# A change to a kernel

A Trainium2 kernel in raw Bass for eight cores. Each change is traced through the code before it is run; then its result is given, and at the end why.

## The inputs

The reference program's inputs, by name, type and shape, before any split over the cores:

~~~text
L0_attn_x: float32 [1, 2048, 256]
L0_attn_w_qkv: float32 [256, 768]
L0_attn_w_o: float32 [256, 256]
L0_ffn_ln_w: float32 [256]
L0_ffn_ff_ln_w: float32 [256]
L0_ffn_wq: float32 [256, 2048]
L0_ffn_wk: float32 [256, 512]
L0_ffn_wv: float32 [256, 512]
L0_ffn_wo: float32 [2048, 256]
L0_ffn_gate_w: float32 [256, 8]
L0_ffn_w1: float32 [8, 256, 896]
L0_ffn_w3: float32 [8, 256, 896]
L0_ffn_w2: float32 [8, 896, 256]
~~~

## The kernel

This version passes the check below. Parts that the changes do not touch are left out, as marked.

~~~python
from contextlib import ExitStack
import concourse.bass as bass
import numpy as np
from concourse import mybir
F32 = mybir.dt.float32
F32R = mybir.dt.float32r
BF16 = mybir.dt.bfloat16
ALU = mybir.AluOpType
ACT = mybir.ActivationFunctionType
AX = mybir.AxisListType
NCORES = 8
P = 128
T = 2048
D = 256
DK = D // P
NT = T // P
CH = 512
NC = T // CH
TPC = CH // P
EPS = 1e-5
NEG = -1e38
OWN = T // NCORES
OWN_B = P // NCORES
OT = OWN // P
HA, HDA = 16, 16
SCALE_A = 1.0 / float(np.sqrt(HDA))
FA = HDA // 2
HB, KVB, HDB = 16, 4, 128
SCALE_B = 1.0 / float(np.sqrt(HDB))
# ... lines 30 to 32 left out
SPAN = T // NJ
# ... lines 34 to 47 left out
class Core:
    def __init__(self, nc, stack):
        self.nc, self.stack = nc, stack
    def sem(self, name):
        return self.stack.enter_context(self.nc.semaphore(name))
    def keep(self, name, shape, dt=F32):
        return self.stack.enter_context(self.nc.sbuf_tensor(name, shape, dt))
def memory(nc, stack):
    def sb(name, shape, dt=F32):
        return stack.enter_context(nc.sbuf_tensor(name, shape, dt))
    def ps(name, shape):
        return stack.enter_context(nc.psum_tensor(name, shape, F32))
# ... lines 60 to 62 left out
def three_products(nc, out, w_hi, w_lo, x_hi, x_lo, first, last):
    nc.tensor.matmul(out, w_hi, x_hi, start=first, stop=False, skip_group_check=True)
    nc.tensor.matmul(out, w_lo, x_hi, start=False, stop=False, skip_group_check=True)
    return nc.tensor.matmul(out, w_hi, x_lo, start=False, stop=last, skip_group_check=True)
def moments(nc, chain, core, tiles, src):
    for t in range(tiles):
        last = nc.vector.bn_stats(core.stats[:, t, :], src(t))
    chain.link(last)
    for t in range(tiles):
        last = nc.vector.bn_aggr(core.mv[:, t, :], core.stats[:, t, :])
# ... lines 73 to 77 left out
def rms_norm_root(nc, chain, core, tiles, src, rooted, answer):
# ... lines 79 to 81 left out
    chain.link(nc.vector.tensor_tensor(ms, ms, core.mv[:, 0:tiles, 1:2], ALU.add))
# ... lines 83 to 88 left out
GROUPS = [(i, g) for i in range(NC) for g in range(NG)]
# ... lines 90 to 96 left out
NQR = 4
NSB = 3
NRB = 4
# ... lines 100 to 103 left out
PIECES = [(n, st, t, c, hh) for n, (i, g) in enumerate(GROUPS) for st in range(2) for t in range(TPC) for c in range(i + 1)
          for hh in range(2)]
KINDS = (1, 0)
RING_STEPS = ("piece", "maxima", "outputs", "rows", "rotate", "project")
def piece_width(i, t, c):
    return CH if c < i else (t + 1) * P
# ... lines 110 to 120 left out
class AttentionOrder:
    SWITCH = {("R", "C"): 0.2, ("C", "R"): 0.2, ("R", "F"): 0.15, ("F", "R"): 0.17, ("F", "C"): 0.1, ("C", "F"): 0.1}
    LANDS, FREES, SLACK, BEHIND, MAXIMA, QUERIES, EARLY = 0.27, 0.18, 0.15, 2, 4.2, 4.5, 0.7
    def __init__(self):
# ... lines 125 to 127 left out
        self.steps += [("queries", n) for n in range(NQR)]
# ... lines 129 to 131 left out
        self.freed = [0.0] * NRB
        self.use = 0
        self.exped, self.valued, self.copied, self.bounded, self.loaded = [], [], {}, {}, {}
        self.asked = {n: 0.0 for n in range(NQR)}
# ... lines 136 to 143 left out
    def start(self, ready, mode, half=0):
        if mode == "R" and self.mode == "R":
            return max(self.now, ready, self.half[half])
        return max(self.now, ready, *self.half) + self.SWITCH.get((self.mode, mode), 0.0)
    def run(self, start, work, mode, half=0):
        self.mode = mode
        if mode == "R":
            self.half[half] = start + work
            self.now = start
        else:
            self.half = [start + work] * 2
            self.now = start + work
        return start + work
    def take(self, freed):
        self.freed[self.use % NRB] = freed
        self.use += 1
    def bank(self):
        return self.freed[self.use % NRB]
    def step(self):
        tries = []
        if self.piece < len(PIECES):
            n, st, t, c, hh = PIECES[self.piece]
            if n in self.asked and GROUPS[n][0] in self.keys:
                ready = max(self.asked[n], self.keys[GROUPS[n][0]])
                tries.append((self.start(max(self.bank(), ready), "R", hh), "piece", self.dve))
# ... lines 169 to 177 left out
        if self.score < GH * len(UNITS_A):
            u, h = divmod(self.score, GH)
            n = UNITS_A[u][0]
            if n in self.loaded and u - NPU < len(self.valued):
                free = self.exped[self.score - NSB] + self.FREES if self.score >= NSB else 0.0
                tries.append((self.start(max(free, self.loaded[n]), "R", h % 2), "score", self.act))
# ... lines 184 to 209 left out
    def do_side(self, start):
        bundle = self.side.pop(0)
        self.side_at += self.gap
        for step in bundle:
            self.steps.append(step)
            if step[0] == "rows":
                end = self.run(self.start(self.bank(), "F"), 0.44, "F")
                self.dve = max(self.dve, end + 0.8) + 0.6
                self.act = max(self.act, end + self.LANDS) + 0.5
                self.take(self.dve + self.FREES)
            elif step[0] == "rotate":
                end = self.run(self.start(self.bank(), "F"), 1.36, "F")
                self.dve = max(self.dve, end + self.LANDS) + 1.25
                self.take(self.dve + self.FREES)
            elif step[0] == "project":
                end = self.run(self.start(self.bank(), "F"), 1.37, "F")
                self.act = max(self.act, end + self.LANDS) + 0.55
                self.take(self.act + self.FREES)
            elif step[0] == "split":
                self.act += 1.0
                self.ask()
            elif step[0] == "keys":
                self.keys[step[1]] = self.now + 10.0
    def ask(self):
        while self.owed and ("split", GROUPS[self.owed[0]][0], 0) in self.steps:
            n = self.owed.pop(0)
            self.steps.append(("queries", n))
            self.asked[n] = max(self.now, *self.half) + self.QUERIES
    def do_piece(self, start):
        n, st, t, c, hh = PIECES[self.piece]
        i = GROUPS[n][0]
        if (st, t, c, hh) == (0, 0, 0, 0):
# ... lines 242 to 248 stand in the diff
        if (st, t, c, hh) == (1, TPC - 1, i, 1):
            self.steps.append(("bound", n))
            self.dve += 0.2
            self.bounded[n] = self.dve
    def do_maxima(self, start):
        n = min(n for n in self.bounded if n not in self.loaded)
        self.steps.append(("maxima", n))
        end = self.run(start, 0.12, "F")
        self.dve = max(self.dve, end + self.LANDS) + 0.5
        self.take(self.dve + self.FREES)
        self.loaded[n] = self.dve + self.MAXIMA
    def turn(self, start=None):
        n = self.turning.pop(0)
        self.steps.append(("outputs", n))
        end = self.run(self.start(max(self.bank(), self.copied[n]), "F"), 0.44, "F")
        self.dve = max(self.dve, end + self.LANDS) + 0.75
        self.take(self.dve + self.FREES)
    def do_score(self, start):
# ... lines 267 to 270 left out
        end = self.run(start, (CH - min(j * P, 2 * P)) / 2400 + 0.017 + (0.15 if kt >= TPC * GROUPS[n][0] else 0.0), "R", h % 2)
        ready = end + self.LANDS
# ... lines 273 to 276 left out
        self.score += 1
        if self.score == GH * FIRST_UNIT[n + 1] and n + NQR < NGR:
            self.owed.append(n + NQR)
            self.ask()
    def do_values(self, start):
        u = len(self.valued)
        n, kt = UNITS_A[u]
        j = max(0, kt - TPC * GROUPS[n][0])
        self.steps.append(("values", u))
        end = self.run(start, 4 * (CH - j * P) / 2400 + 0.03, "C")
        self.valued.append(end + 0.17)
        if u + 1 == FIRST_UNIT[n + 1]:
            self.steps.append(("copy", n))
# ... lines 290 to 301 stand in the diff
        Q = sb("Q_a", [P, NQR, 2, CH], F32R)
        p = sb("p_a", [P, NPU, GH, CH])
# ... lines 304 to 309 stand in the diff
        xn = sb("fr_xn", [P, TPC, D])
        hT_hi = sb("fr_hT_hi", [P, DK, CH], F32R)
        hT_lo = sb("fr_hT_lo", [P, DK, CH], F32R)
        w_hi = sb("fr_w_hi", [P, DK, W], F32R)
        w_lo = sb("fr_w_lo", [P, DK, W], F32R)
        cos = sb("fr_cos", [P, CH])
        sin = sb("fr_sin", [P, CH])
        turn = sb("fr_turn", [P, 4, CH])
        r = sb("fr_r", [P, 2, CH])
        r_hi = sb("fr_r_hi", [P, 2, CH], F32R)
        r_lo = sb("fr_r_lo", [P, 2, CH], F32R)
        stats = sb("fr_stats", [P, NT, 6])
        mv = sb("fr_mv", [P, NT, 2])
# ... lines 323 to 325 left out
        ring = psum("ring_aa", [P, NRB, CH])
# ... lines 327 to 329 left out
        ident_loaded, const_loaded, w_loaded = (core.sem(f"fr_{n}_loaded") for n in ("ident", "const", "w"))
# ... lines 331 to 336 left out
        ring_filled = [core.sem(f"aa_ring_filled{b}") for b in range(NRB)]
        ring_free = [core.sem(f"aa_ring_free{b}") for b in range(NRB)]
        k_loaded = [core.sem(f"aa_k_loaded{g}") for g in range(NG)]
        q_loaded = [core.sem(f"aa_q_loaded{i}") for i in range(NQR)]
# ... lines 341 to 344 left out
        def bank_of(step):
            return ring[:, at[step] % NRB, :]
        def filled(step):
            return ring_filled[at[step] % NRB]
        def free(step):
            return ring_free[at[step] % NRB]
        def wait_filled(eng, step):
            eng.wait_ge(filled(step), at[step] // NRB + 1)
        def wait_freed(eng, step):
            eng.wait_ge(free(step), at[step] // NRB + 1)
# ... lines 355 to 366 left out
        with nc.Block() as block:
            @block.sync
            def _(sp):
                def tables(c):
# ... lines 371 to 373 left out
                    sp.dma_start(cos[:], cos_in[:, c * CH:(c + 1) * CH]).then_inc(tab_loaded, 16)
                    sp.dma_start(sin[:], sin_in[:, c * CH:(c + 1) * CH]).then_inc(tab_loaded, 16)
                def split(c, kind):
                    m = spread(c, kind)
                    dst = qk_a[kind, :, :, :, :, c * CH:(c + 1) * CH]
                    for part, tile, made in ((0, r_hi, r_high), (1, r_lo, r_low)):
                        sp.wait_ge(made, m + 1)
                        for half in range(2):
                            sp.dma_start(dst[:, part, half, :, :], raw(tile[:, half, :])).then_inc(stored, 16)
                def parts(kind, g, hh, c):
                    rows = qk_a[kind].rearrange("h p a f t -> (p a f) h t")
                    return rows[:, GH * g + hh:GH * g + hh + 3:2, c * CH:(c + 1) * CH]
                def keys(i, g):
                    sp.wait_ge(ones_set, 2 * (i + 1))
                    sp.wait_ge(stored, 64 * (spread(i, 1) + 1))
                    for hh in range(2):
                        src = parts(1, g, hh, i)
                        dst = K[hh * HR:hh * HR + TERMS, 2 * g:2 * g + 2, i * CH:(i + 1) * CH]
                        sp.dma_start(raw(dst[0:HDA]), src[0:HDA]).then_inc(k_loaded[g], 16)
                        sp.dma_start(raw(dst[HDA:TERMS]), src).then_inc(k_loaded[g], 16)
                def queries(n):
                    i, g = GROUPS[n]
                    if n >= NQR:
                        done = GH * FIRST_UNIT[n - NQR + 1]
# ... lines 398 to 400 left out
                    for hh in range(2):
                        src = parts(0, g, hh, i)
                        dst = Q[hh * HR:hh * HR + TERMS, n % NQR, :, :]
                        sp.dma_start(raw(dst[0:2 * HDA]), src).then_inc(q_loaded[n % NQR], 16)
                        sp.dma_start(raw(dst[2 * HDA:TERMS]), src[0:HDA]).then_inc(q_loaded[n % NQR], 16)
                def maxima(n):
                    def rows(part):
                        for hh in range(2):
                            at_row = hh * HR + TERMS + part
                            src = (nmT_hi, nmT_lo)[part][8 * hh:8 * hh + 8, n % 2, :]
                            sp.dma_start(raw(Q[at_row:at_row + 1, n % NQR, :, :]), raw(src)).then_inc(max_loaded[n % 2], 16)
# ... lines 412 to 415 left out
                def load_x(c):
                    sp.dma_start(x[:, c * TPC:(c + 1) * TPC, :], x_in[:, c * TPC:(c + 1) * TPC, :]).then_inc(x_loaded[c], 16)
                load_x(0)
                sp.dma_start(w, wa_in).then_inc(w_loaded, 16)
                sp.dma_start(core.ident[:], ident_in).then_inc(ident_loaded, 16)
# ... lines 421 to 423 left out
                for dst, src in consts:
                    sp.dma_start(dst[:], src).then_inc(const_loaded, 16)
# ... lines 426 to 428 left out
            @block.gpsimd
            def _(pool):
                def ones(c):
# ... lines 432 to 434 left out
                    for hh in range(2):
                        rows = slice(hh * HR + HR // 2, (hh + 1) * HR)
                        nc.gpsimd.memset(raw(K[rows, :, c * CH:(c + 1) * CH]), 1.0).then_inc(ones_set, 1)
                        pool.wait_ge(ones_set, 2 * c + hh + 1)
                def norm(c):
# ... lines 440 to 443 left out
                    for t in range(TPC):
                        n = c * TPC + t
                        last = nc.gpsimd.tensor_scalar(xn[:, t, :], x[:, n, :], rstd[:, n, :], shift[:, n, :], ALU.mult, ALU.add)
                    last.then_inc(normed, 1)
                def add(c, kind):
# ... lines 449 to 452 left out
                    wait(pool, r_low, m)
                    nc.gpsimd.tensor_tensor(r[:, 0, :], turn[:, 0, :], turn[:, 1, :], ALU.subtract).then_inc(summed, 1)
                    nc.gpsimd.tensor_tensor(r[:, 1, :], turn[:, 2, :], turn[:, 3, :], ALU.add).then_inc(summed, 1)
                def split(c, kind):
                    if c:
                        low_part(nc.gpsimd, c, kind)
                nc.gpsimd.memset(V[:, :, :, HDA:VA], 1.0).then_inc(v_ones, 1)
                pool.wait_ge(v_ones, 1)
                for what, *which in steps:
                    if what in ("ones", "norm", "sum", "split"):
                        {"ones": ones, "norm": norm, "sum": add, "split": split}[what](*which)
            @block.tensor
            def _(pe):
# ... lines 466 to 475 stand in the diff
                    pe.wait_ge(normed, c + 1)
                    bank = take(("rows", c, dk))
                    for t in range(TPC):
                        last = nc.tensor.transpose(bank[:, t * P:(t + 1) * P], xn[:, t, dk * P:(dk + 1) * P], core.ident[:])
                    last.then_inc(filled(("rows", c, dk)), 1)
                def rotate(c, kind, half):
                    u = 2 * kind + half
                    for dk in range(DK):
                        wait_freed(pe, ("rows", c, dk))
                    if c == 0:
                        pe.wait_ge(w_low, 1)
                    bank = take(("rotate", c, kind, half))
                    for dk in range(DK):
                        last = three_products(nc, bank, w_hi[:, dk, u * P:(u + 1) * P], w_lo[:, dk, u * P:(u + 1) * P],
                                              hT_hi[:, dk, :], hT_lo[:, dk, :], dk == 0, dk == DK - 1)
                    last.then_inc(filled(("rotate", c, kind, half)), 1)
                def project(c, b):
                    bank = take(("project", c, b))
                    for tt in range(2):
                        s = slice((2 * b + tt) * P, (2 * b + tt + 1) * P)
                        for dk in range(DK):
                            last = three_products(nc, bank[:, tt * D:(tt + 1) * D], hT_hi[:, dk, s], hT_lo[:, dk, s],
                                                  w_hi[:, dk, 2 * D:W], w_lo[:, dk, 2 * D:W], dk == 0, dk == DK - 1)
                    last.then_inc(filled(("project", c, b)), 1)
                def piece(n, st, t, c, hh):
                    i, g = GROUPS[n]
                    step = ("piece", n, st, t, c, hh)
# ... lines 503 to 519 stand in the diff
                    nc.tensor.transpose(bank[0:4 * GH, 0:P], nm[:, n % 2, :], core.ident[:]).then_inc(filled(("maxima", n)), 1)
                def outputs(n):
                    bank = take(("outputs", n))
                    pe.wait_ge(o_copied, n + 1)
                    for t in range(TPC):
                        last = nc.tensor.transpose(bank[:, t * P:(t + 1) * P], oT[:, t * P:(t + 1) * P], core.ident[:])
                    last.then_inc(filled(("outputs", n)), 1)
                def score(u, h):
# ... lines 528 to 533 stand in the diff
                    wait(pe, exped, b + 1 - NSB)
                    s = slice(hh * HR, hh * HR + ROWS)
                    bank = ps[:, b % NSB, :]
# ... lines 537 to 543 stand in the diff
                    if kt == 0:
                        if n == 0:
                            pe.wait_ge(v_ones, 1)
                            pe.wait_ge(po_cleared, 1)
                        if g == 0:
                            for b in range(2):
                                wait_freed(pe, ("project", i, b))
                        wait(pe, o_copied, n)
                    pe.wait_ge(exped, GH * (u + 1))
                    for h in range(GH):
                        last = nc.tensor.matmul(po[h * VW:h * VW + VA, c0:CH], V[:, kt, GH * g + h, :], p[:, u % NPU, h, c0:CH],
                                                start=kt == 0, stop=u + 1 == FIRST_UNIT[n + 1], skip_group_check=True)
                    last.then_inc(valued, 1)
                pe.wait_ge(ident_loaded, 16)
                run = {"rows": rows, "rotate": rotate, "project": project, "piece": piece, "maxima": maxima, "outputs": outputs,
                       "score": score, "values": values}
                for what, *which in steps:
                    if what in run:
                        run[what](*which)
            @block.scalar
            def _(act):
                def root(c0, c1):
                    act.wait_ge(chained, 2 if c0 == 0 else 6)
                    nc.scalar.activation(rstd[:, c0 * TPC:c1 * TPC, :], mv[:, c0 * TPC:c1 * TPC, 1:2], ACT.Sqrt,
# ... lines 568 to 577 left out
                def rows(c, dk):
# ... lines 579 to 581 left out
                    nc.scalar.activation(hT_hi[:, dk, :], bank_of(("rows", c, dk)), ACT.Copy).then_inc(hi_done, 1)
# ... lines 583 to 587 left out
                def project(c, b):
                    wait_filled(act, ("project", c, b))
                    t0 = c * TPC + 2 * b
                    nc.scalar.activation(V[:, t0:t0 + 2, :, 0:HDA],
                                         bank_of(("project", c, b)).rearrange("p (t h d) -> p t h d", t=2, h=HA),
                                         ACT.Copy).then_inc(free(("project", c, b)), 1)
                def score(u, h):
                    n, i, g, kt, _, c0 = unit_of(u)
# ... lines 596 to 599 left out
                    nc.scalar.activation(p[:, u % NPU, h, c0:CH], ps[:, b % NSB, c0:CH], ACT.Exp, scale=SCALE_A).then_inc(exped, 1)
# ... lines 601 to 606 left out
                run = {"stats": root, "norm": norm, "rows": rows, "split": split, "project": project, "score": score, "copy": copy}
                for what, *which in steps:
                    if what in run:
                        run[what](*which)
            @block.vector
            def _(dve):
                chain = Chain(dve, chained)
                def spreads(c0, c1):
                    tiles = range(c0 * TPC, c1 * TPC)
# ... lines 616 to 623 left out
                    s = slice(c0 * TPC, c1 * TPC)
                    dve.wait_ge(rooted, 1 if c0 == 0 else 2)
                    chain.link(nc.vector.reciprocal(rstd[:, s, :], rstd[:, s, :]))
                    chain.link(nc.vector.scalar_tensor_tensor(shift[:, s, :], mv[:, s, 0:1], -1.0, rstd[:, s, :], ALU.mult, ALU.mult))
                    dve.sem_inc(shifted, c1 - c0)
                    if c0 == 0:
                        dve.wait_ge(w_high, 1)
                        nc.vector.tensor_tensor(w_lo[:], w, w_hi[:], ALU.subtract).then_inc(w_low, 1)
                def rows(c, dk):
                    step = ("rows", c, dk)
                    dve.wait_ge(hi_done, c * DK + dk + 1)
                    nc.vector.tensor_tensor(hT_lo[:, dk, :], bank_of(step), hT_hi[:, dk, :], ALU.subtract).then_inc(free(step), 1)
                def rotate(c, kind, half):
                    step = ("rotate", c, kind, half)
                    dve.wait_ge(tab_loaded, 32 * (c + 1))
                    wait(dve, summed, 2 * spread(c, kind))
                    wait_filled(dve, step)
                    bank = bank_of(step)
                    nc.vector.tensor_tensor(turn[:, 2 * half, :], bank, cos[:], ALU.mult)
                    nc.vector.tensor_tensor(turn[:, 3 if half == 0 else 1, :], bank, sin[:], ALU.mult).then_inc(free(step), 1)
                def split(c, kind):
                    if c == 0:
                        low_part(nc.vector, c, kind)
                def piece(n, st, t, c, hh):
# ... lines 648 to 656 stand in the diff
                        dve.wait_ge(ring_free[b], last // NRB + 1)
                    if n >= 2:
                        wait_filled(dve, ("maxima", n - 2))
                    nc.vector.tensor_reduce(nm[:, n % 2, :], mx[:, n % 2, :, 0:GROUPS[n][0] + 1], axis=AX.X, op=ALU.max,
                                            negate=True).then_inc(max_ready, 1)
                def maxima(n):
                    step = ("maxima", n)
                    bank = bank_of(step)[0:4 * GH, 0:P]
                    wait_filled(dve, step)
                    wait(dve, max_loaded[n % 2], n // 2 * 64)
                    nc.vector.tensor_copy(nmT_hi[:, n % 2, :], bank).then_inc(max_hi, 1)
                    dve.wait_ge(max_hi, n + 1)
                    nc.vector.tensor_tensor(nmT_lo[:, n % 2, :], bank, nmT_hi[:, n % 2, :], ALU.subtract).then_inc(free(step), 1)
                def outputs(n):
# ... lines 671 to 675 left out
                    bank = bank_of(step).rearrange("p (t h v) -> p t h v", t=TPC, v=VW)
                    nc.vector.reciprocal(orec[:], bank[:, :, :, HDA:VA]).then_inc(inverted, 1)
                    dve.wait_ge(inverted, n + 1)
                    dst = O_all[:, i * TPC:(i + 1) * TPC, g * GH * HDA:(g + 1) * GH * HDA].rearrange("p t (h d) -> p t h d", h=GH)
                    nc.vector.tensor_tensor(dst, bank[:, :, :, 0:HDA], orec[:].broadcast_to([P, TPC, GH, HDA]),
                                            ALU.mult).then_inc(free(step), 1)
                nc.vector.memset(core.eps[:], EPS).then_inc(set_up, 1)
                nc.vector.memset(po[:], 0.0).then_inc(po_cleared, 1)
                run = {"stats": spreads, "rows": rows, "rotate": rotate, "split": split, "piece": piece, "bound": bound, "maxima": maxima,
                       "outputs": outputs}
                for what, *which in steps:
                    if what in run:
                        run[what](*which)
class OutputRows:
# ... lines 690 to 692 left out
    def __init__(self, core, O_all, x_in, wo_in):
        self.core, self.nc, self.O_all, self.x_in, self.wo_in = core, core.nc, O_all, x_in, wo_in
        rows = core.spare[:, 0:4 * TPC * D].rearrange("p (n t d) -> p n t d", n=4, t=TPC)
        self.x, self.R, self.xn = rows[:, 0:2, :, :], rows[:, 2, :, :], rows[:, 3, :, :]
# ... lines 697 to 711 left out
    def load_x(self, sp, c):
        sp.dma_start(self.x[:, c % 2, :, :], self.x_in[:, c * TPC:(c + 1) * TPC, :]).then_inc(self.x_loaded[c % 2], 16)
    def turn(self, pe, c, tr):
        wait(pe, self.lo, c * DK)
        for dk in range(DK):
            for t in range(TPC):
                last = self.nc.tensor.transpose(tr[:, dk, t * P:(t + 1) * P], self.O_all[:, c * TPC + t, dk * P:(dk + 1) * P], self.core.ident[:])
        last.then_inc(self.turned, 1)
    def project(self, pe, c, py, tiles=range(TPC)):
# ... lines 721 to 740 left out
        core = self.core
# ... lines 742 to 757 left out
    def norms(self, dve, chain, c, py):
        nc, core, shift, R = self.nc, self.core, self.shift, self.R
# ... lines 760 to 771 left out
        for t in range(TPC):
            last = nc.vector.scalar_tensor_tensor(xc(t), y(t), core.rstd[:, t, :], xc(t), ALU.mult, ALU.add)
# ... lines 774 to 778 left out
        for t in range(TPC):
            last = nc.vector.tensor_scalar(R[:, t, :], xc(t), core.mv[:, t, 0:1], core.rstd[:, t, :], ALU.subtract, ALU.mult)
        last.then_inc(self.R_done, 1)
        dve.wait_ge(self.R_done, c + 1)
        moments(nc, chain, core, TPC, lambda t: R[:, t, :])
        mean, ms = core.mv[:, :, 0:1], core.rstd[:]
        chain.link(nc.vector.tensor_tensor(ms, mean, mean, ALU.mult))
        chain.link(nc.vector.tensor_tensor(ms, ms, core.mv[:, :, 1:2], ALU.add))
# ... lines 787 to 790 left out
def rotate_unit(nc, eng, name, u, bufs, sems, tables, dst):
    bank_of, sw, tc, ts = bufs
    bank = bank_of(u)
# ... lines 794 to 809 left out
    elif name == "sum":
# ... lines 811 to 815 left out
        eng.tensor_tensor(dst, *parts, ALU.add).then_inc(rotated, 1)
def stage_middle(core, out_rows, wkv_in, cos_in, sin_in, cos_q_in, sin_q_in, K, V, Q, hq, for_queries):
# ... lines 818 to 820 left out
    with ExitStack() as st:
        sb, psum = memory(nc, st)
        x, R, xn = out_rows.x, out_rows.R, out_rows.xn
        w = K[:, :, T - CH:T]
        out_rows.place(sb, V[:, NT - 1, :].rearrange("p (k d) -> p k d", k=DK))
# ... lines 826 to 834 left out
        py = psum("md_py", [P, 2, CH])
# ... lines 836 to 850 left out
        last = (NC - 2) % 2
# ... lines 852 to 857 left out
        def queries_of(n):
            g, h0 = 2 * n // REP, 2 * n % REP
            return Q[:, g, :, h0:h0 + 2, :].rearrange("p j h r -> p h j r")
# ... lines 861 to 866 left out
        with nc.Block() as block:
            @block.sync
            def _(sp):
                def load_tables(c):
                    sp.dma_start(cos[:, c % 2, :], cos_in[:, c * CH:(c + 1) * CH]).then_inc(tab_loaded[c % 2], 16)
                    sp.dma_start(sin[:, c % 2, :], sin_in[:, c * CH:(c + 1) * CH]).then_inc(tab_loaded[c % 2], 16)
# ... lines 873 to 878 left out
                for c in range(NC):
                    sp.wait_ge(out_rows.R_done, c + 1)
                    sp.wait_ge(x_done, c + 1)
                    for t in range(TPC):
                        b = c * TPC + t
                        r0 = (b * OWN_B) % P
                        for dst, src in ((core.X, x_out[0:OWN_B, t, :]), (core.R, R[0:OWN_B, t, :])):
# ... lines 886 to 898 left out
            @block.tensor
            def _(pe):
# ... lines 901 to 903 left out
                def turn_h(c):
# ... lines 905 to 907 left out
                    for dk in range(DK):
                        for t in range(TPC):
                            last = nc.tensor.transpose(tr[:, dk, t * P:(t + 1) * P], xn[:, t, dk * P:(dk + 1) * P], core.ident[:])
# ... lines 911 to 927 left out
                def queries(n):
# ... lines 929 to 934 left out
                    for h in range(2):
                        h0 = (n % PER_PIECE * 2 + h) * HDB
                        for dk in range(DK):
                            hi, lo = (part[:, dk, h0:h0 + HDB] for part in q_parts[n // PER_PIECE])
# ... lines 939 to 963 left out
            @block.scalar
            def _(act):
                def high_h(c):
                    act.wait_ge(h_turned, c + 1)
                    wait(act, v_done, (c - 1) * TPC)
                    for dk in range(DK):
                        nc.scalar.activation(hT_hi[:, c % 2, dk, :], tr[:, dk, :], ACT.Copy,
                                             scale=core.wcol[:, 0, dk:dk + 1]).then_inc(h_hi, 1)
# ... lines 972 to 978 left out
                def norm_h(c):
                    act.wait_ge(chained, c * LINKS + SCALE_AT)
                    wait(act, h_turned, c)
                    for t in range(TPC):
                        last = nc.scalar.activation(xn[:, t, :], R[:, t, :], ACT.Copy, scale=core.rstd[:, t, :])
# ... lines 984 to 990 left out
                def unit(c, g):
# ... lines 992 to 994 left out
                    nc.scalar.activation(V[:, n, :], pv[:, n % 2, :], ACT.Copy).then_inc(v_out, 1)
# ... lines 996 to 1031 left out
            @block.gpsimd
            def _(pool):
                def shift_x(c):
                    pool.wait_ge(chained, c * LINKS + ADDED_AT)
                    wait(pool, own_stored, c * 2 * TPC * 16)
                    nc.gpsimd.tensor_tensor(x_out[:], x[:, c % 2, :, :], out_rows.shift[:].broadcast_to([P, TPC, D]), ALU.add).then_inc(x_done, 1)
                pool.wait_ge(chained, SCALE_AT)
                nc.gpsimd.tensor_tensor(xn, R, core.rstd[:].broadcast_to([P, TPC, D]), ALU.mult).then_inc(normed, 1)
                low_weights(pool, 1)
                shift_x(0)
                for c in range(NC):
                    pool.wait_ge(tab_loaded[c % 2], 32 * (c // 2 + 1))
                    for g in range(KVB):
                        u = c * KVB + g
                        rotate_unit(nc, pool, "sin", u, bufs, rot, tables(c), None)
                        rotate_unit(nc, nc.gpsimd, "sum", u, bufs, rot, tables(c), K[:, g, c * CH:(c + 1) * CH])
# ... lines 1048 to 1052 left out
            @block.vector
            def _(dve):
# ... lines 1055 to 1057 left out
                def low_h(c):
                    for dk in range(DK):
                        dve.wait_ge(h_hi, c * DK + dk + 1)
                        nc.vector.scalar_tensor_tensor(hT_lo[:, c % 2, dk, :], tr[:, dk, :], core.wcol[:, 0, dk:dk + 1],
# ... lines 1062 to 1116 left out
def stage_attention_b(core, K, V, Q, wob_in, gate_in, tri_in, w_first):
    nc = core.nc
    order, pieces = attention_b_plan()
    UNITS, NP = len(order), len(pieces)
    first = [min(k for k, piece in enumerate(pieces) if piece[0] == n) for n in range(UNITS)]
    end = first[1:] + [NP]
    BANKS, AHEAD, NPB, NPT, NU = 5, 2, 4, 4, 4
    extras = {}
    for g in range(KVB):
        last = end[(g + 1) * NJ - 1] - 1
        for at, what in ((last + 2, ("outputs", g, 0)), (last + 3, ("outputs", g, 1)), (last + 5, ("project", g, 0))):
            extras.setdefault(at, []).append(what)
# ... lines 1129 to 1133 left out
    with ExitStack() as st:
        sb, psum = memory(nc, st)
        p = sb("b_p", [P, NPB, CH])
        pT = sb("b_pT", [P, NPT, CH])
        mx = sb("b_mx", [P, NU, CH // P])
# ... lines 1139 to 1158 left out
        def ends_unit(k):
            return k + 1 in end
# ... lines 1161 to 1166 left out
        with nc.Block() as block:
            @block.sync
# ... lines 1169 to 1179 left out
            @block.tensor
            def _(pe):
                def scores(k):
# ... lines 1183 to 1186 left out
                    last = nc.tensor.matmul(out, Q[:, g, j, :, :].rearrange("p h r -> p (h r)"), K[:, g, k0 * P:(k0 + size) * P],
                                            start=True, stop=not ends_unit(k), skip_group_check=True)
                    if ends_unit(k):
                        last = nc.tensor.matmul(out[:, width(k) - SPAN:], core.identb[:], core.maskb[:], start=False, stop=True,
                                                skip_group_check=True)
# ... lines 1192 to 1201 left out
                def turn(k):
# ... lines 1203 to 1205 left out
                    for i in range(pieces[k][2]):
                        last = nc.tensor.transpose(bank(use)[:, i * P:(i + 1) * P], p[:, k % NPB, i * P:(i + 1) * P], core.ident[:])
                    last.then_inc(turned, 1)
                def values(k):
# ... lines 1210 to 1214 left out
                    for i in range(size):
                        last = nc.tensor.matmul(po[:], pT[:, k % NPT, i * P:(i + 1) * P], V[:, k0 + i, g * HDB:(g + 1) * HDB],
                                                start=k0 + i == 0, stop=ends_unit(k) and i == size - 1, skip_group_check=True)
                    last.then_inc(valued, 1)
                def outputs(g, u):
# ... lines 1220 to 1222 left out
                    for i in range(NJ // OT):
                        last = nc.tensor.transpose(bank(use)[:, i * P:(i + 1) * P], o[:, g % 2, u * NJ // OT + i, :], core.ident[:])
# ... lines 1225 to 1250 left out
            @block.scalar
# ... lines 1252 to 1284 left out
            @block.gpsimd
# ... lines 1286 to 1290 left out
            @block.vector
            def _(dve):
                def maximum(k):
# ... lines 1294 to 1296 left out
                    nc.vector.tensor_reduce(mx[:, u, i:i + 1], ps[:, k % BANKS, 0:width(k)], axis=AX.X, op=ALU.max).then_inc(piece_maxed, 1)
                    if ends_unit(k):
                        dve.wait_ge(piece_maxed, k + 1)
                        nc.vector.tensor_reduce(bias[:, u:u + 1], mx[:, u, 0:i + 1], axis=AX.X, op=ALU.max, negate=True).then_inc(maxed, 1)
                        dve.wait_ge(maxed, n + 1)
                        if n >= NU:
                            dve.wait_ge(exped, end[n - NU])
# ... lines 1304 to 1308 left out
                def output(n):
                    g, j = order[n]
                    u = n % NU
                    dve.wait_ge(exped, end[n])
                    nc.vector.tensor_reduce(rrec[:, u:u + 1], rsum[:, u, 0:end[n] - first[n]], axis=AX.X, op=ALU.add).then_inc(summed, 1)
# ... lines 1314 to 1316 left out
                    dve.wait_ge(valued, end[n])
# ... lines 1318 to 1322 left out
                def add(g):
                    dve.wait_ge(y_done, g + 1)
                    wait(dve, y_out, g)
                    nc.vector.tensor_tensor(core.R[:], core.R[:], bank(("project", g, 0)).rearrange("p (u d) -> p u d", u=OT),
                                            ALU.add).then_inc(y_out, 1)
                for k in range(BANKS):
                    maximum(k)
                for k in range(SLOTS_B + 1):
# ... lines 1331 to 1339 left out
                    for what, g, u in extras.get(k - 1, ()):
                        if what == "project":
                            add(g)
def stage_experts(core, w_in, out):
# ... lines 1344 to 1346 left out
    with ExitStack() as st:
        sb, psum = memory(nc, st)
# ... lines 1349 to 1354 left out
        top, tot = (sb(f"e_{n}", [P, OT, 1]) for n in ("top", "tot"))
# ... lines 1356 to 1362 left out
        py = psum("e_py", [P, 2, OT, CH])
# ... lines 1364 to 1374 left out
        def w13(w, half, dk):
            c0 = (half * DK + dk) * P
            return w[:, c0:c0 + P]
# ... lines 1378 to 1380 left out
        with nc.Block() as block:
            @block.sync
            def _(sp):
# ... lines 1384 to 1388 left out
                sp.dma_start(out, core.X[:]).then_inc(stored, 16)
                sp.wait_ge(stored, 16)
            @block.tensor
            def _(pe):
                pe.wait_ge(normed, 1)
                for dk in range(DK):
                    for t in range(OT):
                        last = nc.tensor.transpose(tr[:, dk, t * P:(t + 1) * P], xn[:, t, dk * P:(dk + 1) * P], core.ident[:])
# ... lines 1397 to 1431 left out
            @block.scalar
            def _(act):
# ... lines 1434 to 1452 left out
                for dk in range(DK):
                    nc.scalar.activation(hT_hi[:, dk, :], tr[:, dk, :], ACT.Copy, scale=core.wcol[:, 1, dk:dk + 1]).then_inc(h_hi, 1)
                act.wait_ge(h_lo, DK)
                for dk in range(DK):
                    nc.scalar.activation(hf[:, dk, :], tr[:, dk, :], ACT.Copy, scale=core.wcol[:, 1, dk:dk + 1]).then_inc(hf_done, 1)
# ... lines 1458 to 1471 left out
            @block.gpsimd
# ... lines 1473 to 1475 left out
            @block.vector
            def _(dve):
                chain = Chain(dve, chained)
                def shift_logits():
# ... lines 1480 to 1482 left out
                    chain.link(nc.vector.tensor_reduce(top[:], logits[:], axis=AX.X, op=ALU.max))
                    nc.vector.tensor_tensor(gates[:], logits[:], top[:].broadcast_to([P, OT, NE]), ALU.subtract).then_inc(shifted, 1)
                def route():
# ... lines 1486 to 1494 left out
                    chain.link(nc.vector.tensor_tensor(gt[:], gt[:], eq[:], ALU.add))
                    chain.link(nc.vector.tensor_reduce(rank[:], gt[:], axis=AX.X, op=ALU.add))
# ... lines 1497 to 1499 left out
                    chain.link(nc.vector.tensor_reduce(tot[:], ex[:], axis=AX.X, op=ALU.add))
# ... lines 1501 to 1509 left out
                def output(e):
                    dve.wait_ge(multiplied, (e + 1) * FT)
                    wait(dve, y_out, OT * e)
                    for t in range(OT):
                        nc.vector.scalar_tensor_tensor(core.R[:, t, :], py[:, e % 2, t, 0:D], gates[:, t, e:e + 1], core.R[:, t, :],
                                                       ALU.mult, ALU.add).then_inc(y_out, 1)
                rms_norm_root(nc, chain, core, OT, lambda t: core.R[:, t, :], rooted, 1)
                for t in range(OT):
                    last = nc.vector.tensor_scalar(xn[:, t, :], core.R[:, t, :], core.rstd[:, t, :], None, ALU.mult)
# ... lines 1519 to 1521 left out
                for dk in range(DK):
                    nc.vector.scalar_tensor_tensor(hT_lo[:, dk, :], tr[:, dk, :], core.wcol[:, 1, dk:dk + 1], hT_hi[:, dk, :],
# ... lines 1524 to 1540 left out
                output(NE - 1)
                dve.wait_ge(y_out, OT * NE)
                layer_norm_root(nc, chain, core, OT, lambda t: core.R[:, t, :], rooted, 2)
                for t in range(OT):
                    last = nc.vector.tensor_scalar(xn[:, t, :], core.R[:, t, :], core.mv[:, t, 0:1], core.rstd[:, t, :], ALU.subtract, ALU.mult)
                chain.link(last)
                nc.vector.tensor_tensor(core.X[:], core.X[:], xn[:], ALU.add).then_inc(normed, 1)
def program(nc, x, ident, identb, pick, mask_q, mask_k, maskb, wcol, cos_a, sin_a, cos_b, sin_b, cos_q, sin_q, wa, woa, wkv, wq, wob,
            gate, tri, w_experts, out):
    with ExitStack() as root:
        core = Core(nc, root)
        qk_a = nc.dram_tensor("qk_a", [2, HA, 2, 2, FA, T], F32, kind="Internal").ap()
        core.X = core.keep("X_own", [P, OT, D])
# ... lines 1554 to 1560 stand in the diff
        core.stats = core.keep("stats", [P, TPC, 6])
        core.mv = core.keep("mv", [P, TPC, 2])
        core.rstd = core.keep("rstd", [P, TPC, 1])
        core.shift = core.keep("shift", [P, TPC, 1])
        core.gate = core.keep("gate", [P, DK, NE])
# ... lines 1566 to 1572 stand in the diff
            O_all = O_then_Q[:].rearrange("p (t d) -> p t d", t=NT)
# ... lines 1574 to 1580 stand in the diff
                sb_q, _ = memory(nc, st_q)
                hq = sb_q("hq_hi", [P, DK, OWN], F32R), sb_q("hq_lo", [P, DK, OWN], F32R)
                weights = query_weights(core, wq, sb_q("md_wq", [P, DK * HB * HDB])[:])
                stage_middle(core, out_rows, wkv, cos_b, sin_b, cos_q, sin_q, K, V, Q, hq, weights)
            stage_attention_b(core, K, V, Q, wob, gate, tri, w_experts[0])
        stage_experts(core, w_experts, out)
def order_in_block(core):
    o = np.arange(P)
    return np.lexsort((o // NCORES, (o - core) % NCORES))
def shape_constants(core):
    f = np.float32
    bf = mybir.dt.np(BF16)
    offset = order_in_block(core)
    pos = (np.arange(NT)[:, None] * P + offset[None, :]).reshape(T).astype(f)
    inv_a = (f(1.0) / np.power(f(10000.0), np.arange(0, HDA, 2, dtype=f) / f(HDA))).astype(f)
    ang_a = (pos[None, :] * inv_a[:, None]).astype(f)
    inv_b = np.power(f(1000000.0), -np.arange(0, HDB, 2, dtype=f) / f(HDB)).astype(f)
    ang_b = (pos[None, :] * inv_b[:, None]).astype(f)
    cos_b = np.concatenate([np.cos(ang_b)] * 2).astype(f)
    sin_b = np.concatenate([-np.sin(ang_b), np.sin(ang_b)]).astype(f)
    own = (np.arange(NT)[:, None] * P + np.arange(OWN_B)[None, :]).reshape(OWN)
    twice = lambda tab: np.ascontiguousarray(np.repeat(tab[:, own][:, None, :], 2, axis=1))
    def by_half(square):
# ... lines 1604 to 1609 stand in the diff
    query = row // OWN_B * P + offset[row % OWN_B]
# ... lines 1611 to 1617 stand in the diff
    def rows(w):
        w = np.asarray(w)
        return np.ascontiguousarray(w.reshape(-1, P, w.shape[-1]).transpose(1, 0, 2))
    wqkv = np.asarray(i["L0_attn_w_qkv"])
    qk = wqkv[:, :2 * D].reshape(D, 2, HA, 2, FA).transpose(0, 1, 3, 2, 4).reshape(D, 2 * D)
    wa = np.concatenate([qk, wqkv[:, 2 * D:]], axis=1)
    def pairs(w, n):
        return np.asarray(w).reshape(D, n, HDB // 2, 2).transpose(0, 1, 3, 2).reshape(D, n * HDB)
    wkv = np.concatenate([pairs(i["L0_ffn_wk"], KVB), np.asarray(i["L0_ffn_wv"])], axis=1)
    w1, w3, w2 = (np.asarray(i[f"L0_ffn_{n}"]) for n in ("w1", "w3", "w2"))
    w13 = np.stack([w1, w3], axis=1).reshape(NE, 2, DK, P, FT, P).transpose(0, 3, 4, 1, 2, 5).reshape(NE, P, FT, 2 * DK * P)
    w_experts = np.concatenate([w13, w2.reshape(NE, FT, P, D).transpose(0, 2, 1, 3)], axis=3)
    wcol = np.stack([np.asarray(i["L0_ffn_ln_w"]), np.asarray(i["L0_ffn_ff_ln_w"])])
    return dict(wcol=np.ascontiguousarray(wcol.reshape(2, DK, P).transpose(2, 0, 1)), wa=rows(wa), woa=rows(i["L0_attn_w_o"]),
                wkv=rows(wkv), wq=rows(pairs(i["L0_ffn_wq"], HB)), wob=rows(i["L0_ffn_wo"]), gate=rows(i["L0_ffn_gate_w"]),
                w_experts=np.ascontiguousarray(w_experts))
def kernel(**inputs):
# ... lines 1635 to 1637 left out
    x = np.asarray(inputs["L0_attn_x"])[0].reshape(NT, P, D)
    in_maps = [{**shared, **shape_constants(c), "x": np.ascontiguousarray(x[:, order_in_block(c), :].transpose(1, 0, 2))}
               for c in range(NCORES)]
    nc = bacc.Bacc("TRN2", target_bir_lowering=False, num_devices=NCORES)
    args = {n: nc.dram_tensor(f"in_{n}", a.shape, mybir.dt.from_np(a.dtype), kind="ExternalInput").ap()
# ... lines 1643 to 1646 left out
    y = np.stack([np.asarray(r.results[c]["out"]) for c in range(NCORES)])
    return y.transpose(2, 1, 0, 3).reshape(1, T, D)
~~~

## The check

Each version is built for the chip and then run in the instruction-level simulator with its race detector on. The run must end, and the outputs must be finite and agree with the reference within bounds. A version can fail by a data race, a semaphore race, a deadlock, NaN or inf, wrong values, a read of memory that it has not written, or a refusal by the build. The simulator fills memory that was never written with NaN and refuses most reads of bytes that still belong to an earlier tile.

## Change 1, to the kernel above

~~~diff
--- before.py
+++ after.py
@@ -242,7 +242,7 @@
             self.next_side()
         self.steps.append(("piece",) + PIECES[self.piece])
         w = piece_width(i, t, c)
-        end = self.run(start, max(w, 2 * P) / 2400 + 0.017 + (0.15 if c == i else 0.0), "R", hh)
+        end = self.run(start, max(w, 2 * P) / 2400 + 0.017, "R", hh)
         self.dve = max(self.dve, end + self.LANDS) + 0.075 + w / 960
         self.take(self.dve + self.FREES)
         self.piece += 1
@@ -290,12 +290,12 @@
             self.act = max(self.act, end + self.LANDS) + 0.55
             self.copied[n] = self.act + self.FREES
             self.turning.append(n)
-def stage_attention_a(core, x_in, wa_in, cos_in, sin_in, ident_in, consts, masks, x, V, O_all, qk_a):
+def stage_attention_a(core, x_in, wa_in, cos_in, sin_in, ident_in, consts, masks, mask_q, x, V, O_all, qk_a):
     nc = core.nc
     W = 3 * D
     steps = attention_a_steps()
     at = {step: r for r, step in enumerate(s for s in steps if s[0] in RING_STEPS)}
-    pick, mask_q, mask_k = masks
+    pick, mask_k = masks
     with ExitStack() as st:
         sb, psum = memory(nc, st)
         K = sb("K_a", [P, NSTACK, T], F32R)
@@ -304,6 +304,7 @@
         oT = sb("oT_a", [P, CH])
         orec = sb("orec_a", [P, TPC, GH, 1])
         mx = sb("mx_a", [P, 2, 4 * GH, NC])
+        masked = sb("masked_a", [P, NRB, CH], BF16)
         nm = sb("nm_a", [P, 2, 4 * GH])
         nmT_hi = sb("nmT_hi_a", [4 * GH, 2, P], F32R)
         nmT_lo = sb("nmT_lo_a", [4 * GH, 2, P], F32R)
@@ -466,10 +467,10 @@
                 def take(step):
                     wait(pe, free(step), at[step] // NRB)
                     return bank_of(step)
-                def hide(block, hh, mask):
+                def hide(block, hh):
                     s = slice(hh * HR, (hh + 1) * HR)
                     for part in range(2):
-                        last = nc.tensor.matmul(block, pick[s, part, :], mask[s, part, :], start=False, stop=part == 1,
+                        last = nc.tensor.matmul(block, pick[s, part, :], mask_k[s, part, :], start=False, stop=part == 1,
                                                 skip_group_check=True)
                     return last
                 def rows(c, dk):
@@ -503,17 +504,12 @@
                     if (st, t, c, hh) == (0, 0, 0, 0):
                         pe.wait_ge(k_loaded[g], 64 * (i + 1))
                         pe.wait_ge(q_loaded[n % NQR], 64 * (n // NQR + 1))
-                        if n == 0:
-                            pe.wait_ge(const_loaded, 16 * len(consts))
                     bank = take(step)
                     w = piece_width(i, t, c)
                     wide = max(w, 2 * P)
                     s = slice(hh * HR, hh * HR + TERMS)
-                    last = nc.tensor.matmul(bank[:, 0:wide], Q[s, n % NQR, st, t * P:(t + 1) * P],
-                                            K[s, 2 * g + st, c * CH:c * CH + wide], start=True, stop=c < i, skip_group_check=True)
-                    if c == i:
-                        last = hide(bank[:, t * P:(t + 1) * P], hh, mask_q)
-                    last.then_inc(filled(step), 1)
+                    nc.tensor.matmul(bank[:, 0:wide], Q[s, n % NQR, st, t * P:(t + 1) * P], K[s, 2 * g + st, c * CH:c * CH + wide],
+                                     start=True, stop=True, skip_group_check=True).then_inc(filled(step), 1)
                 def maxima(n):
                     bank = take(("maxima", n))
                     pe.wait_ge(max_ready, n + 1)
@@ -528,6 +524,8 @@
                     n, i, g, kt, diagonal, c0 = unit_of(u)
                     st, hh = divmod(h, 2)
                     if kt == 0 and st == 0:
+                        if n == 0:
+                            pe.wait_ge(const_loaded, 16 * len(consts))
                         pe.wait_ge(max_loaded[n % 2], (n // 2 + 1) * 64)
                     b = GH * u + h
                     s0 = min(c0, 2 * P)
@@ -537,7 +535,7 @@
                     last = nc.tensor.matmul(bank[:, s0:CH], K[s, 2 * g + st, kt * P:(kt + 1) * P], Q[s, n % NQR, st, s0:CH], start=True,
                                             stop=not diagonal, skip_group_check=True)
                     if diagonal:
-                        last = hide(bank[:, c0:c0 + P], hh, mask_k)
+                        last = hide(bank[:, c0:c0 + P], hh)
                     last.then_inc(scored[b % NSB], 1)
                 def values(u):
                     n, i, g, kt, _, c0 = unit_of(u)
@@ -648,9 +646,15 @@
                     step = ("piece", n, st, t, c, hh)
                     i = GROUPS[n][0]
                     wait_filled(dve, step)
-                    col = (hh * 2 + st) * TPC + t
-                    nc.vector.tensor_reduce(mx[:, n % 2, col, c:c + 1], bank_of(step)[:, 0:piece_width(i, t, c)], axis=AX.X,
-                                            op=ALU.max).then_inc(free(step), 1)
+                    top = mx[:, n % 2, (hh * 2 + st) * TPC + t, c:c + 1]
+                    w = piece_width(i, t, c)
+                    if c < i:
+                        nc.vector.tensor_reduce(top, bank_of(step)[:, 0:w], axis=AX.X, op=ALU.max).then_inc(free(step), 1)
+                        return
+                    if (n, st, t, hh) == (0, 0, 0, 0):
+                        dve.wait_ge(const_loaded, 16 * len(consts))
+                    nc.vector.tensor_tensor_reduce(masked[:, at[step] % NRB, 0:w], bank_of(step)[:, 0:w], mask_q[:, CH - w:CH], 1.0, NEG, ALU.add, ALU.max,
+                                                   top).then_inc(free(step), 1)
                 def bound(n):
                     for b in range(NRB):
                         last = max(at[s] for s in at if s[0] == "piece" and s[1] == n and at[s] % NRB == b)
@@ -1554,7 +1558,8 @@
         core.R = core.keep("R_own", [P, OT, D])
         core.ident = core.keep("ident", [P, P])
         core.identb = core.keep("identb", [P, P], BF16)
-        masks = [core.keep(name, [P, 2, P], BF16) for name in ("pick", "mask_q", "mask_k")]
+        masks = [core.keep(name, [P, 2, P], BF16) for name in ("pick", "mask_k")]
+        mask_q_all = core.keep("mask_q", [P, CH], BF16)
         core.maskb = core.keep("maskb", [P, SPAN], BF16)
         core.wcol = core.keep("wcol", [P, 2, DK])
         core.eps = core.keep("eps", [P, 1])
@@ -1566,7 +1571,7 @@
         core.tri = core.keep("tri", [P, NE, NE])
         core.spare = core.keep("spare", [P, FT * WE])
         core.router_loaded, core.expert_loaded = core.sem("router_loaded"), core.sem("expert_loaded")
-        consts = ((core.identb, identb), (masks[0], pick), (masks[1], mask_q), (masks[2], mask_k), (core.maskb, maskb), (core.wcol, wcol))
+        consts = ((core.identb, identb), (masks[0], pick), (mask_q_all, mask_q), (masks[1], mask_k), (core.maskb, maskb), (core.wcol, wcol))
         with ExitStack() as st:
             sb, _ = memory(nc, st)
             O_then_Q = sb("O_then_Q", [P, NT * D])
@@ -1574,7 +1579,7 @@
             Q = O_then_Q[:].rearrange("p (g j h r) -> p g j h r", g=KVB, j=NJ, h=REP)
             out_rows = OutputRows(core, O_all, x, woa)
             V_a = core.spare[:, 0:NT * HA * VA].rearrange("p (t h d) -> p t h d", t=NT, h=HA)
-            stage_attention_a(core, x, wa, cos_a, sin_a, ident, consts, masks, O_all, V_a, O_all, qk_a)
+            stage_attention_a(core, x, wa, cos_a, sin_a, ident, consts, masks, mask_q_all, O_all, V_a, O_all, qk_a)
             K = sb("K_b", [P, KVB, T])
             V = sb("V_b", [P, NT, KVB * HDB])
             with ExitStack() as st_q:
@@ -1604,6 +1609,7 @@
         parts = square.reshape(2, P // 2, P).transpose(1, 0, 2)
         return np.ascontiguousarray(np.concatenate([parts, parts])).astype(bf)
     later = np.where(offset[None, :] > offset[:, None], NEG, 0.0)
+    mask_q = np.concatenate([np.zeros((P, CH - P)), later], axis=1).astype(bf)
     at = np.arange(SPAN)
     key = at // P * P + offset[at % P]
     row = np.arange(P) % QROWS
@@ -1611,7 +1617,7 @@
     maskb = np.where(key[None, :] > query[:, None], NEG, 0.0).astype(bf)
     e = np.arange(NE)
     tri = np.broadcast_to((e[None, :] < e[:, None]).astype(f), (P, NE, NE))
-    return dict(ident=np.eye(P, dtype=f), identb=np.eye(P, dtype=f).astype(bf), pick=by_half(np.eye(P)), mask_q=by_half(later), mask_k=by_half(later.T), maskb=maskb,
+    return dict(ident=np.eye(P, dtype=f), identb=np.eye(P, dtype=f).astype(bf), pick=by_half(np.eye(P)), mask_q=mask_q, mask_k=by_half(later.T), maskb=maskb,
                 cos_a=np.tile(np.cos(ang_a).astype(f), (HA, 1)), sin_a=np.tile(np.sin(ang_a).astype(f), (HA, 1)),
                 cos_b=cos_b, sin_b=sin_b, cos_q=twice(cos_b), sin_q=twice(sin_b), tri=np.ascontiguousarray(tri))
 def layouts(i):
~~~

### Trace

1. Hunks in order.
- Planner `do_piece`: the 0.15 term for a diagonal piece goes.
- `stage_attention_a`: takes `mask_q` as its own parameter; `masks` is now `pick, mask_k`.
- New SBUF tensor `masked_a`, [P, NRB, CH] BF16.
- `hide`: loses its mask argument and always uses `mask_k`.
- PE `piece`: one matmul, no `hide`, no wait on `const_loaded`.
- PE `score`: gains that wait at `n == 0`, `kt == 0`, `st == 0`.
- PE `score` diagonal: the call loses an argument.
- DVE `piece`: splits into `tensor_reduce` for `c < i` and `tensor_tensor_reduce` for `c == i`, with a wait on `const_loaded`.
- `program`: `mask_q` becomes [P, CH] BF16; `consts` and the call are re-indexed.
- Host: `mask_q` is [P, 512], zeros and then `later`.

2. Planner. Does a new order of steps risk a deadlock? The time passed to `run` changes only estimates; `do_piece` appends the same steps. Each engine walks the same `steps` list, and `at` is computed from that list, so bank numbers and counts follow whatever order results. Readiness tests such as `n in self.asked` and `u - NPU < len(self.valued)` still gate it. Some planner lines are left out; the printed ones offer no backward dependency.

3. Names and shapes. `masks` holds two tensors, unpacked into two. `consts` still has six entries: identb, pick, mask_q, mask_k, maskb, wcol; masks[0] gets pick and masks[1] gets mask_k. The target is therefore still 16*6 = 96. The host array `mask_q` is (128, 384) zeros joined with (128, 128), giving (128, 512), equal to the SBUF tensor. `mask_k=by_half(later.T)` is unchanged, as is `pick`. All agree.

4. `const_loaded` on PE. Which PE instructions read constants from that set in this stage? `hide` reads `pick` and `mask_k`, now only from `score`. The first score is u = 0, h = 0: `divmod(0, 2)` gives st = 0, hh = 0, with n = 0 and kt = 0, so `pe.wait_ge(const_loaded, 16 * len(consts))` precedes its matmuls. Later scores come behind it on PE. Transposes use `core.ident`, guarded by `ident_loaded`. The removed early wait leaves nothing exposed.

5. `const_loaded` on DVE. The first reader of `mask_q` is piece n = 0. `GROUPS[0]` is (0, 0), so i = 0 and the only c is 0: the early `return` for `c < i` is not taken. `PIECES` begins with (0, 0, 0, 0, 0), so `(n, st, t, hh) == (0, 0, 0, 0)` holds and DVE waits for 96. Hidden later pieces come after this wait in the same stream. Could the wait hang? SP issues these DMAs on its own queue, and the old PE wait stood at the same point in the order. All six must land to reach 96, so a full count means full data. Closed.

6. Mask values, by hand. t = 0: w = 128, `mask_q[:, 384:512]` is exactly `later`. t = 2: w = 384, `mask_q[:, 128:512]` gives 256 zeros then `later` on columns 256 to 383, which is block t. t = 3: w = 512, the whole tensor. Is the orientation right? The stationary operand is Q, so output partitions are queries and columns are keys; `later[p, k]` is NEG where `offset[k] > offset[p]`. The old `hide(..., mask_q)` added the same square to `bank[:, t*P:(t+1)*P]`. Correct.

7. Operator. The operands are bank times [128, w] fp32 in PSUM, `mask_q` BF16 in SBUF, scale 1.0, initial NEG, add then max, result in `top` [P, 1] fp32. Only one tensor input is in PSUM, which the Trainium skill's PSUM page requires of a VectorE instruction. Output goes to SBUF, where BF16 is a legal write. The sum reaches about -1e38, within the bf16 and fp32 range, so no inf. Each row has its own diagonal key unmasked, so the max is finite and above NEG. If the accumulated value were rounded through bf16, the row's shift would move slightly; the same shift enters every exponent of that row and the ones column of V divides it out. Does the builder's low-precision check object to a BF16 `out`? The accumulated destination is fp32 and the BF16 tensor is elementwise scrap; the builder's own test is not printed, and the Trainium skill does not say. This remains a small risk.

8. `masked` as scratch. Slot is `at[step] % NRB`, the same index as the ring bank. Two writes to one slot: is the second ordered after the first? Take r = 5 and r = 9, both bank 1. DVE at r = 5 increments `ring_free[1]` on completion. PE's `take` for r = 9 waits `ring_free[1] >= 9 // 4 = 2`, which includes uses 1 and 5; its matmul then increments `ring_filled[1]`, and DVE's `wait_filled` waits for 3. The second write follows the first through PE. If r = 9 is another kind, the chain passes through its own free to r = 13. A first use in a slot has no predecessor. With one slot for all, back-to-back writes would be unordered; with four indexed by bank they go to different slots, and the writes to one slot are ordered. Nobody reads `masked`.

9. `mx` and `free`. Each piece still increments `free(step)` exactly once, on either branch, attached to the instruction that also reads the bank. `bound` waits on `ring_free[b]` up to the last piece of each bank before reading `mx`, so the accumulator output is complete by then. The reuse of `mx[:, n % 2]` after `bound(n - 2)` goes by the unchanged semaphores `max_ready` and `ring_filled`: `bound(n)` still has `wait_filled(("maxima", n - 2))`. A piece writing column c of n needs the older read done; `steps` ordering and PE's own queue stand as they did, and the new instruction has the same filled wait in front. No new exposure.

10. PSUM. `piece` is now a single matmul with `start=True, stop=True`, width max(w, 256); it overwrites its columns and DVE reads only 0:w. For t = 0, 256 columns of K at `c*CH` lie within the loaded chunk. PE writing another bank while DVE reads this one does not collide, banks being separate.

11. Space. `masked` adds 4*512*2 = 4096 bytes per partition and `mask_q` grows from 512 to 1024, so 4608 in all. `NPU`, `FT`, `WE` and several allocations are left out, so the total cannot be formed.

12. Weighing. The riskiest new access is the DVE write into `masked`, closed by `take`'s wait on `free` and `wait_filled`. The mask arithmetic, constants and operand rules hold. What remains is space and the builder's view of the BF16 output, neither shown to fail. The forecast is a pass.

Verdict before the run: it passes the check (chance of passing: 77 in 100).

### Result

The version passed the check. It also gave the right result on a Trainium2 chip.

## Why change 1 passed

A near version failed with a data race:

~~~text
RaceCondition: Single-core race (core 0)
WRITE(masked_a) without proper synchronization with prior op WRITE(masked_a) which is DVE instruction #52, but this WRITE is only synchronized with DVE instructions through #51.
[cut]
~~~

From that version to this one:

~~~diff
--- before.py
+++ after.py
@@ -305,5 +305,5 @@
         orec = sb("orec_a", [P, TPC, GH, 1])
         mx = sb("mx_a", [P, 2, 4 * GH, NC])
-        masked = sb("masked_a", [P, CH], BF16)
+        masked = sb("masked_a", [P, NRB, CH], BF16)
         nm = sb("nm_a", [P, 2, 4 * GH])
         nmT_hi = sb("nmT_hi_a", [4 * GH, 2, P], F32R)
@@ -654,5 +654,5 @@
                     if (n, st, t, hh) == (0, 0, 0, 0):
                         dve.wait_ge(const_loaded, 16 * len(consts))
-                    nc.vector.tensor_tensor_reduce(masked[:, 0:w], bank_of(step)[:, 0:w], mask_q[:, CH - w:CH], 1.0, NEG, ALU.add, ALU.max,
+                    nc.vector.tensor_tensor_reduce(masked[:, at[step] % NRB, 0:w], bank_of(step)[:, 0:w], mask_q[:, CH - w:CH], 1.0, NEG, ALU.add, ALU.max,
                                                    top).then_inc(free(step), 1)
                 def bound(n):
~~~

The riskiest new access is a scratch write: every diagonal piece makes `nc.vector.tensor_tensor_reduce` write an elementwise result that nothing reads. Two such writes can follow each other on the Vector engine with no wait that covers the earlier one.

The line that keeps it right is `masked[:, at[step] % NRB, 0:w]`. The scratch slot is the ring bank's index. Before PE refills a bank, `wait(pe, free(step), at[step] // NRB)` in `take` needs the increment that the earlier Vector instruction on that bank gives through `.then_inc(free(step), 1)`. The Vector engine then passes `wait_filled(dve, step)`. So a second write to a slot follows the first through PE.

The near version had `masked` as [P, CH], one region for all four banks. Neighbouring pieces sit in different banks, so their waits prove only older uses finished. Its message says this: the write is synchronized only through DVE instruction #51, while the earlier writer of `masked_a` is #52. Likely these are adjacent diagonal pieces; the later writer's number is not printed.

The rule comes from the message: the detector asks for a wait or an explicit drain even between two writes on the Vector engine. The bound on uses per slot comes from the code.

The trace in hindsight. Step 8 decided it: it ran the slot reuse at bank 1 and said that one slot for all would be unordered, which the near version's run confirms. Recounted: use 9 waits for a free count of 2, given by uses 1 and 5, and for a filled count of 3. Step 11 recounts as 4096 + 512 = 4608 bytes.

Step 9 gives a wrong reason. The wait in `bound(n)` on `("maxima", n - 2)` runs after every piece of n has written `mx`, so it can guard only the rewrite of `nm`. The reuse of `mx` is covered by the waits on `ring_free[b]` in `bound(n - 1)`: they stand ahead of the pieces of n in the Vector engine's order and count increments of its pieces of n - 1, which come after the older read. Step 9 also says that the order of `steps` stands as it did, but the planner's changed estimate may alter it, as step 2 allowed. The other steps hold.

The result settles step 7's doubt about the BF16 output and step 11's unformed space total: the build accepted both. Step 2 rested on left-out planner lines, which the passing run settles for this order. Step 7's guess that rounding in the row's shift would cancel was not needed to reach the verdict.

To carry over. When a fused reduce gains a throwaway elementwise output in a raw kernel, check that each scratch slot is rewritten only after a wait covering its last writer, as by indexing it with the ring bank whose free and filled waits already order it.
